# A change to a kernel

A Trainium2 kernel in raw Bass. Each change is traced through the code before it is run; then its result is given, and at the end why.

## The inputs

From the reference program:

~~~python
kernel_name = 'mk_cond_resid_d2_seqx_r2_135c8f'
~~~

The reference program's inputs, by name, type and shape:

~~~text
x: float32 [64, 128, 2048]
itok_B_0_15: int32 [64]
itok_B_78_3631: int32 [64]
L0_cond_weights: float32 [16, 128, 128]
L1_cond_log_dt: float32 [128]
L1_cond_C: float32 [128, 64, 2]
L1_cond_log_A_real: float32 [128, 64]
L1_cond_A_imag: float32 [128, 64]
L1_cond_D: float32 [128]
~~~

## The kernel

This version passes the check below. Parts that the changes do not touch are left out, as marked.

~~~python
import math
from contextlib import ExitStack
import concourse.bass as bass
from concourse import mybir
F32 = mybir.dt.float32
F16 = mybir.dt.float16
I32 = mybir.dt.int32
U8 = mybir.dt.uint8
ALU = mybir.AluOpType
ACT = mybir.ActivationFunctionType
P = 128
NB, H, T = 64, 128, 2048
NC = 16
NM = 64
Q = 256
NJ = T // Q
JJ = 2
NG = NJ // JJ
ROWS = JJ * NB
HT = H // 2
NS = 9
US = 8.0
KS = 256.0
ROUND = 1.5 * 2.0 ** 23
TWO_PI_HI = 6.28125
TWO_PI_LO = 2 * math.pi - TWO_PI_HI
LN2_HI = 0.693359375
LN2_LO = math.log(2.0) - LN2_HI
KROW = 3 * P
MUL, ADD, SUB = ALU.mult, ALU.add, ALU.subtract
TAPS = 30
PIECES = 5
BRIDGE = 9
RUNUP = 20
LENGTHS = 8
TURN = 44
WAVES = 5
XS = 6
STAGES = 4
KEPT, HELD, BOTH = 10, 4, 1
KEPT_PLACES = (8, 9, 4, 5, 6, 7, 0, 1, 2, 3)
SPLIT_FROM = NB - KEPT - HELD
HELD_FROM, BOTH_FROM = NB - HELD, NB - BOTH
RING = 6
EARLY = 16
PAIRS = H // 2
UN = 4
PEELED = 3
LOOPS = (PAIRS - 4 - PEELED + 1) // UN
def ap(t, offset, dims, parts=P, first=0):
    width = 1
    for n in t.shape[1:]:
        width *= n
    return bass.AP(t, offset + first * width, [[width, parts]] + [list(d) for d in dims])
def build(nc, x, cond, length, w_in, log_dt, c_in, log_a, a_im, d_in, out):
    u_dram = nc.dram_tensor("u_scratch", [H, ROWS, NG, Q], F32, kind="Internal")
    k_dram = nc.dram_tensor("k_scratch", [H, 2, KROW], F16, kind="Internal")
    ctx = ExitStack()
    with ctx:
        def sb(name, shape, dt, where=ctx):
            return where.enter_context(nc.sbuf_tensor(name, shape, dt))
        def sem(name):
            return ctx.enter_context(nc.semaphore(name))
        cond_sb = sb("cond_sb", [1, NB], I32)
        len_i = sb("len_i", [P, 1], I32)
        len_f = sb("len_f", [P, NG + 1], F32)
        row_i = sb("row_i", [P, 1], I32)
        row_f = sb("row_f", [P, 1], F32)
        pad = sb("pad", [P, 8], F32)
        d_col = sb("d_col", [P, 1], F32)
        act_in = sb("act_in", [P, 1], F32)
        ident = sb("ident", [P, P], F32)
# ... lines 73 to 80 left out
        w_f = sb("w_f", [P, NC, H], F32, mixing)
        x_f = [sb(f"x_f{i}", [P, T], F32, mixing) for i in range(XS - 2)]
        w_buf = [sb(f"w_buf{i}", [P, H], F32, mixing) for i in range(XS)]
        x_f += [sb(f"x_f{i}", [P, T], F32, mixing) for i in range(XS - 2, XS)]
        stage = [sb(f"stage{i}", [P, JJ, NG, Q], F32, mixing) for i in range(STAGES)]
        mixing.close()
        rows = ExitStack()
        u_row = [sb(f"u_row{i}", [P, 2, NG, Q], F32, rows) for i in range(3)]
        u_t = [sb(f"u_t{i}", [P, 2, 2, 2, NG * ROWS], F16, rows) for i in range(2)]
        sb("rows_pad", [P, (XS - 2) * T + (XS + NC) * H - (3 * 2 * NG * Q + 2 * 4 * NG * ROWS)], F32, rows)
        u_row += [sb("u_row3", [P, 2, NG, Q], F32, rows)]
        u_t += [sb("u_t2", [P, 2, 2, 2, NG * ROWS], F16, rows)]
        kept = [sb(f"kept{i}", [P, NG, Q], F32, rows) for i in range(KEPT)]
        rows.close()
        sb("mixing_bytes", [P, XS * T + (XS + NC) * H + KEPT * NG * Q], F32)
        making = ExitStack()
        waves = sb("waves", [P, 2 * NS + 1, H], F32, making)
# ... lines 98 to 107 left out
        tables = ExitStack()
        st_sb = [sb(f"st_sb{i}", [P, 2, 2, NG * ROWS], F16, tables) for i in range(2)]
        g_x = [sb(f"g_x{i}", [P, 2, Q], F32, tables) for i in range(2)]
        g_y = [sb(f"g_y{i}", [P, 2, Q], F32, tables) for i in range(2)]
        g_sb = [sb(f"g_sb{i}", [P, 2, 2, Q], F16, tables) for i in range(4)]
        gt_sb = [sb(f"gt_sb{i}", [P, 2, 2, 2, P], F16, tables) for i in range(2)]
        lam_sb = [sb(f"lam_sb{i}", [P, 2, 2, 2, NM], F16, tables) for i in range(2)]
        toep = [sb(f"toep{i}", [P, 2, 2, Q], F16, tables) for i in range(4)]
        u_t += [sb("u_t3", [P, 2, 2, 2, NG * ROWS], F16, tables)]
        tables.close()
        sb("making_bytes", [P, 9728 + 2 * NG * Q], F32)
# ... lines 119 to 130 left out
        ring_s = ExitStack()
        ring = [sb(f"ring{i}", [P, NG, Q], F32, ring_s) for i in range(RING)]
        ring_s.close()
        outs = ExitStack()
        x_t = [sb("x_t0", [P, 2, 2, NG * ROWS], F16, outs)]
        o_last = sb("o_sb3", [P, NG, Q], F32, outs)
        x_t += [sb("x_t1", [P, 2, 2, NG * ROWS], F16, outs)]
        o_sb = [sb(f"o_sb{i}", [P, NG, Q], F32, outs) for i in range(3)] + [o_last]
        outs.close()
        sb("shaping_bytes", [P, H * 16 + 256 + NS + 1 + 13 * H + 1 + P + 2 * HT * 16], F32)
        bank = ctx.enter_context(nc.psum_tensor("bank", [P, 8, 512], F32))
        s_in = [sem(f"s_in{i}") for i in range(5)]
        s_const, s_tr, s_dve, s_pool = (sem(n) for n in ("s_const", "s_tr", "s_dve", "s_pool"))
        s_turn, s_wave, s_abs = (sem(n) for n in ("s_turn", "s_wave", "s_abs"))
        s_tab, s_msk, s_zero = (sem(n) for n in ("s_tab", "s_msk", "s_zero"))
        s_km, s_kh, s_kl, s_kd = (sem(n) for n in ("s_km", "s_kh", "s_kl", "s_kd"))
        s_x = [sem(f"s_x{i}") for i in range(XS)]
        s_w = sem("s_w")
        s_mm, s_ev = sem("s_mm"), sem("s_ev")
        s_us = [sem(f"s_us{i}") for i in range(STAGES)]
        s_ring = [sem(f"s_ring{i}") for i in range(RING)]
        s_early, s_late, s_last, s_kept = (sem(n) for n in ("s_early", "s_late", "s_last", "s_kept"))
        s_ev_dve = sem("s_ev_dve")
        s_row = [[sem(f"s_row{i}_{h}") for h in range(2)] for i in range(4)]
        s_store = [sem(f"s_store{i}") for i in range(4)]
        s_t = [sem(f"s_t{i}") for i in range(4)]
        s_ut, s_uh, s_ul = (sem(n) for n in ("s_ut", "s_uh", "s_ul"))
        s_gx, s_gs, s_gh, s_g, s_go, s_lam = (
            sem(n) for n in ("s_gx", "s_gs", "s_gh", "s_g", "s_go", "s_lam"))
        s_gt = [sem(f"s_gt{i}") for i in range(2)]
        s_gturn = sem("s_gturn")
        s_st, s_sth, s_stl = (sem(n) for n in ("s_st", "s_sth", "s_stl"))
        s_xt, s_tz = sem("s_xt"), sem("s_tz")
        s_out, s_y, s_ov = (sem(n) for n in ("s_out", "s_y", "s_ov"))
        block = ctx.enter_context(nc.Block())
        class Chain:
            def __init__(self, eng, s):
                self.eng, self.s, self.n = eng, s, 0
            def __call__(self, ins):
                ins.then_inc(self.s, 1)
                self.n += 1
                self.eng.wait_ge(self.s, self.n)
        def slots(eng, body):
            for c in range(PAIRS + 2):
                body(0, c)
        def has(i, c):
            return not isinstance(i, int) or 0 <= c < PAIRS
        def half_buffer(n, j):
            if n < HELD_FROM:
                return kept[KEPT_PLACES[n - SPLIT_FROM]] if j else ring[(n - SPLIT_FROM) % RING]
            if j:
                return ring[(n - SPLIT_FROM) % RING]
            k = n - HELD_FROM
            t = x_f[XS - HELD // 2 + k // 2]
            return ap(t, k % 2 * NG * Q, [[Q, NG], [1, Q]])
        def split_halves(n):
            return [1] if n < HELD_FROM else [0] if n < BOTH_FROM else [0, 1]
        def wait(eng, s, value):
            if not isinstance(value, int) or value > 0:
                eng.wait_ge(s, value)
        def at(j):
            return (j % NG * JJ + j // NG) * NB
        def state(t, part, j):
            return ap(t, part * NG * ROWS + at(j), [[2 * NG * ROWS, 2], [1, NB]])
        def new_state(j):
            return bank[:, 0:2, at(j - 1):at(j - 1) + NB]
        def store_last(eng, j, v):
            eng.wait_ge(s_ov, 4 * PAIRS - 1 + v)
            dst = bass.AP(out.tensor, (H - 1) * T + j * NG * Q + v * 2 * Q, [[H * T, NB], [1, 2 * Q]])
            eng.dma_start(dst, o_sb[3][j * NB:(j + 1) * NB, 2 * v:2 * v + 2, :].rearrange("p g t -> p (g t)"))\
                .then_inc(s_store[3], 16)
        @block.sync
        def _(sp):
            sp.dma_start(cond_sb[:, :], cond.rearrange("(a b) -> a b", a=1)).then_inc(s_in[3], 16)
            sp.dma_start(w_f[:, :, :], w_in.rearrange("s c d -> c s d")).then_inc(s_in[2], 16)
            def load_x(n):
                wait(sp, s_mm, n - XS + 1)
                sp.dma_start(x_f[n % XS][:, :], x[n, :, :]).then_inc(s_x[n % XS], 16)
            def store_u(n, s):
                dst = bass.AP(u_dram, n * NG * Q, [[ROWS * NG * Q, H], [NB * NG * Q, JJ], [1, NG * Q]])
                sp.dma_start(dst, stage[n % STAGES][:, :, :, :].rearrange("p j a t -> p j (a t)")).then_inc(s, 16)
            def store_half(n, j, first, last, s):
                dst = bass.AP(u_dram, (first * ROWS + j * NB + n) * NG * Q, [[ROWS * NG * Q, last - first], [1, NG * Q]])
                sp.dma_start(dst, half_buffer(n, j)[first:last, :, :].rearrange("p a t -> p (a t)")).then_inc(s, 16)
            load_x(0)
            sp.dma_start(nat[0][:, 0:NM], log_a[:, :]).then_inc(s_in[0], 16)
            sp.dma_start(nat[0][:, NM:P], log_a[:, :]).then_inc(s_in[0], 16)
            sp.dma_start(nat[1][:, 0:NM], a_im[:, :]).then_inc(s_in[0], 16)
            sp.dma_start(nat[1][:, NM:P], a_im[:, :]).then_inc(s_in[0], 16)
            sp.dma_start(nat[2][:, 0:P], c_in.rearrange("h n c -> h (n c)")).then_inc(s_in[0], 16)
            sp.dma_start(nat[2][:, P:2 * P], c_in.rearrange("h n c -> h (n c)")).then_inc(s_in[0], 16)
            sp.dma_start(logs[:, 0, :], log_dt.partition_broadcast(P)).then_inc(s_in[1], 16)
            for n in range(1, XS):
                load_x(n)
            for n in range(NB):
                if 1 <= n <= NB - XS:
                    load_x(n + XS - 1)
                if n == LENGTHS:
                    for j in range(JJ):
                        sp.dma_start(len_i[j * NB:(j + 1) * NB, :], length.rearrange("(b a) -> b a", a=1),
                                     allow_slow_non_contiguous=True).then_inc(s_in[4], 16)
                    sp.dma_start(d_col[:, :], d_in.rearrange("(h a) -> h a", a=1)).then_inc(s_in[4], 16)
                sp.wait_ge(s_ev, 2 * (n + 1) if n < NB - 1 else 2 * NB - 1)
                if n < SPLIT_FROM:
                    store_u(n, s_us[n % STAGES])
                    continue
                for j in range(JJ):
                    if j in split_halves(n):
                        if (n, j) == (NB - 1, 1):
                            sp.wait_ge(s_ev_dve, 1)
                        store_half(n, j, 0, EARLY, s_early)
                for j in range(JJ):
                    if j not in split_halves(n):
                        store_half(n, j, 0, H, s_ring[(n - SPLIT_FROM) % RING])
            def load_u(i, c, h):
                wait(sp, s_ov, 4 * (UN * i + c - 4) + 2 * h + 2)
                sp.dma_start(u_row[c % 4][:, h, :, :].rearrange("p g q -> p (g q)"),
                             bass.AP(u_dram, (2 * (UN * i + c) + h) * (ROWS * NG * Q), [[NG * Q, ROWS], [1, NG * Q]]))\
                    .then_inc(s_row[c % 4][h], 16)
            def load_toeplitz(i, c):
                wait(sp, s_out, 4 * (UN * i + c - 3))
                src = bass.AP(k_dram, (UN * i + c) * (4 * KROW), [[1, P], [KROW, 4], [1, Q]])
                sp.dma_start(toep[c % 4][:, :, :, :].rearrange("p h a t -> p (h a) t"), src)\
                    .then_inc(s_t[c % 4], 16)
            def transpose_g(i, c):
                for lo in (0, NM):
                    sp.dma_start(gt_sb[c % 2][:, :, :, :, lo:lo + NM].rearrange("p h a b m -> p (h a b) m"),
                                 g_sb[c % 4][NM - lo:P - lo, :, :, :].rearrange("p h a t -> p (h a t)"),
                                 transpose=True).then_inc(s_gt[c % 2], 16)
            def store_out(i, c, h):
                o = 2 * (c % 2) + h
                if (c, h) == (PAIRS - 1, 1):
                    for v in range(2):
                        store_last(sp, 0, v)
                    return
                sp.wait_ge(s_ov, 4 * (UN * i + c) + 2 * h + 2)
                for j in range(JJ):
                    dst = bass.AP(out.tensor, (2 * (UN * i + c) + h) * T + j * NG * Q, [[H * T, NB], [1, NG * Q]])
                    sp.dma_start(dst, o_sb[o][j * NB:(j + 1) * NB, :, :].rearrange("p g t -> p (g t)"))\
                        .then_inc(s_store[o], 16)
            for r in range(STAGES):
                sp.wait_ge(s_us[r], 16 * len(range(r, SPLIT_FROM, STAGES)))
            for r in range(RING):
                sp.wait_ge(s_ring[r], 16 * len(range(r, BOTH_FROM - SPLIT_FROM, RING)))
            sp.wait_ge(s_early, 16 * (KEPT + HELD + BOTH))
            load_u(0, 0, 0)
            load_u(0, 0, 1)
            sp.wait_ge(s_kd, 80)
            load_toeplitz(0, 0)
            for h in range(2):
                load_u(0, 1, h)
            load_toeplitz(0, 1)
            def slot(i, c):
                if c == 1:
                    sp.wait_ge(s_late, 16 * HELD)
                if c == EARLY // 2 - 2:
                    sp.wait_ge(s_kept, 16 * KEPT)
                if has(i, c + 2) and c > 0:
                    load_u(i, c + 2, 0)
                if has(i, c + 1) and c > 0:
                    wait(sp, s_st, 7 * (UN * i + c) - 6)
                    sp.sem_inc(s_go, 1)
                    sp.wait_ge(s_g, 4 * (UN * i + c + 2))
                    sp.sem_inc(s_go, 1)
                    transpose_g(i, c + 1)
                if has(i, c - 2):
                    store_out(i, c - 2, 1)
                if c == 0:
                    for n in (NB - 2, NB - 1, NB - 4, NB - 3):
                        store_half(n, 0, EARLY, H, s_late)
                    load_u(i, c + 2, 0)
                if has(i, c + 2):
                    load_u(i, c + 2, 1)
                    load_toeplitz(i, c + 2)
                if c == 0:
                    store_half(NB - 1, 1, EARLY, H, s_last)
                elif c < EARLY // 2 - 2:
                    for n in range(SPLIT_FROM + 2 * c - 2, SPLIT_FROM + 2 * c):
                        store_half(n, 1, EARLY, H, s_kept)
                if has(i, c - 1):
                    store_out(i, c - 1, 0)
# ... lines 312 to 315 left out
        def _(pool):
# ... lines 317 to 337 left out
            PORTIONS = [(h, z) for h in range(2) for z in range(2)]
            def outer(i, c):
                r, n = c % 2, UN * i + c
                wait(pool, s_g, 4 * (n - 1))
                for dst, ta, tb in ((g_x, a_re, b_re), (g_y, a_imt, b_imt)):
# ... lines 343 to 352 left out
            def outer_lo(i, c):
                pool.wait_ge(s_gh, UN * i + c + 1)
                for h, z in PORTIONS:
                    part = slice(z * P, (z + 1) * P)
                    pool.tensor_tensor(out=g_sb[c % 4][:, h, 1, part], in0=g_x[c % 2][:, h, part],
                                       in1=g_sb[c % 4][:, h, 0, part], op=SUB).then_inc(s_g, 1)
            def make_lambda(i, c):
                n = UN * i + c
                wait(pool, s_st, 7 * (n - 1))
                for h, a in PORTIONS:
                    pool.tensor_tensor(out=lam_sb[c % 2][:, h, a, :, :], in0=eyes[:, :, :],
                                       in1=ap(lam_v, 8 * n + 4 * h + 2 * a, [[1, 2], [0, NM]]), op=MUL).then_inc(s_lam, 1)
            def weights(n):
                sel = pool.value_load(cond_sb[0:1, n:n + 1], min_val=0, max_val=NC - 1)
                wait(pool, s_mm, n - XS + 1)
                pool.tensor_tensor(out=w_buf[n % XS][:, :], in0=ap(w_f, sel * H, [[1, H]]), in1=ident[:, :], op=ADD)\
                    .then_inc(s_w, 1)
            do2 = Chain(pool, s_pool)
            pool.wait_ge(s_in[2], 16)
            pool.wait_ge(s_in[3], 16)
            for n in range(NB):
                weights(n)
# ... lines 375 to 382 left out
                if n == TAPS + PIECES + XS:
                    outer_lo(0, 0)
                    outer_lo(0, 1)
                    for k in range(2):
                        pool.wait_ge(s_kl, 2 * k + 2)
                        for part in range(2):
                            dst = bass.AP(k_dram, (2 * HT * k + part) * KROW + P, [[16, 16], [2 * KROW, HT], [1, 16]])
                            pool.dma_start(dst, k_body[k][:, part, :, :]).then_inc(s_kd, 16)
                    pool.wait_ge(s_kl, PIECES)
                    pool.dma_start(k_dram.ap()[:, :, 0:P], k_head[:, :, :]).then_inc(s_kd, 16)
            def slot(i, c):
                if has(i, c + 2):
                    outer(i, c + 2)
                if has(i, c + 1):
                    make_lambda(i, c + 1)
                if has(i, c + 2):
                    outer_lo(i, c + 2)
            slots(pool, slot)
        @block.tensor
        def _(pe):
            pe.wait_ge(s_const, 2)
            for _ in range(RUNUP):
                pe.matmul(bank[:, 0, 0:P], ident[:, :], ident[:, :], start=True, stop=True)
            def taps(piece, b):
                if piece == 0:
                    pe.wait_ge(s_tab, 1)
                if piece < PIECES - 1:
                    for h in range(32):
                        last = pe.matmul(bank[0:16, b, h * 16:(h + 1) * 16], k_lhs[:, 32 * piece + h, :],
                                         b_re[:, 32 * piece + h, :], start=True, stop=True)
                else:
                    last = pe.matmul(bank[:, b, 0:1], c_top[:, :], b_re[:, 0, 0:1], start=True, stop=True)
                last.then_inc(s_km, 1)
            def turned(piece, b):
                c, h = piece // 2, piece % 2
                pe.wait_ge(s_g, 4 * (c + 1))
                for a in range(2):
                    for tb in range(2):
                        k = 2 * a + tb
                        last = pe.matmul(bank[:, b, k * P:(k + 1) * P], g_sb[c][:, h, a, tb * P:(tb + 1) * P],
                                         swap[:, :, :].rearrange("p a m -> p (a m)"), start=True, stop=True)
                last.then_inc(s_gturn, 1)
            for n in range(NB):
                wait(pe, s_ev, 2 * (n - 1))
                if n == 1:
                    pe.wait_ge(s_in[0], 96)
                    srcs = [nat[0][:, 0:P], nat[1][:, 0:P],
                            ap(nat[2], 0, [[P, 2], [2, NM]]), ap(nat[2], 1, [[P, 2], [2, NM]])]
# ... lines 431 to 438 left out
                if 0 <= turn < 4:
                    turned(turn, 4 * (n % 2))
                pe.wait_ge(s_x[n % XS], 16 * (n // XS + 1))
                pe.wait_ge(s_w, n + 1)
                for k in (1, 2, 3, 0):
                    if k == 0 and 0 <= piece < PIECES:
                        pe.wait_ge(s_kl, piece + 1)
                    if k == 0 and 0 <= turn < 4:
                        pe.wait_ge(s_gt[turn // 2], 16 * (turn % 2 + 1))
                    last = pe.matmul(bank[:, 4 * (n % 2) + k, :], w_buf[n % XS][:, :],
                                     x_f[n % XS][:, k * 512:(k + 1) * 512], start=True, stop=True)
                last.then_inc(s_mm, 1)
            def transpose_u(i, c, k):
                q, g, n = k // NG, k % NG, UN * i + c
                if k % 8 == 0:
                    pe.wait_ge(s_row[c % 4][k // 8], 16 * (i + c // 4 + 1))
                if g == 0:
                    wait(pe, s_ul, 4 * n + q - 3)
                h, tb = q // 2, q % 2
                last = pe.transpose(bank[:, 4 + q, g * P:(g + 1) * P],
                                    u_row[c % 4][:, h, g, tb * P:(tb + 1) * P], ident[:, :])
                if g == NG - 1:
                    last.then_inc(s_ut, 1)
            SPLIT = ((0, 0), (1, 0), (0, 1))
            def inputs_to_state(i, c):
                n = UN * i + c
                pe.wait_ge(s_gt[c % 2], 32 * (UN // 2 * i + c // 2 + 1))
                pe.wait_ge(s_ul, 4 * n + 4)
                wait(pe, s_stl, 7 * n)
                for h in range(2):
                    for m, (tb, (a, b)) in enumerate((tb, ab) for tb in range(2) for ab in SPLIT):
                        last = pe.matmul(bank[:, h, 0:(NJ - 1) * NB], gt_sb[c % 2][:, h, a, 1 - tb, :],
                                         u_t[c % 4][:, h, tb, b, 0:(NJ - 1) * NB],
                                         start=(m == 0), stop=(m == 5))
                last.then_inc(s_st, 1)
            def advance(i, c, j):
                n = UN * i + c
                pe.wait_ge(s_lam, 4 * n + 4)
                pe.wait_ge(s_sth, 7 * n + j)
                pe.wait_ge(s_stl, 7 * n + j)
                for h in range(2):
                    for m, (a, b) in enumerate(SPLIT):
                        last = pe.matmul(bank[:, h, at(j):at(j) + NB],
                                         lam_sb[c % 2][:, h, a, :, :].rearrange("p k m -> p (k m)"),
                                         st_sb[c % 2][:, h, b, at(j):at(j) + NB], start=False, stop=(m == 2),
                                         skip_group_check=True)
                last.then_inc(s_st, 1)
            def out_part(i, c, k, between):
                h, gr, n = k // NG, k % NG, UN * i + c
                u, g, t, st = u_t[c % 4], g_sb[c % 4], toep[c % 4], st_sb[c % 2]
                y, col, rows_ = 2 + (k // 2) % 2, (gr % 2) * Q, slice(gr * ROWS, (gr + 1) * ROWS)
                if k == 0:
                    pe.wait_ge(s_tz, n + 1)
                    pe.wait_ge(s_xt, 2 * n + 2)
                if k % 2 == 0:
                    wait(pe, s_y, 4 * n + k // 2 - 1)
                if h == 0:
                    pe.wait_ge(s_sth, 7 * n + NG + gr)
                    pe.wait_ge(s_stl, 7 * n + NG + gr)
                first = True
                for tb in range(2):
                    for a in range(2):
                        for b in range(2 - a):
                            pe.matmul(bank[:, y, col + tb * P + NM:col + Q], u[:, h, tb, a, rows_],
                                      t[:, h, b, NM:Q - tb * P], start=first, stop=False, skip_group_check=True)
                            if first:
                                between(2 * k)
                            first = False
                    for b in range(2):
                        pe.matmul(bank[:, y, col + tb * P:col + tb * P + NM], x_t[c % 2][:, h, tb, rows_],
                                  t[:, h, b, 0:NM], start=False, stop=False, skip_group_check=True)
                for m, (a, b) in enumerate(SPLIT):
                    last = pe.matmul(bank[:, y, col:col + Q], st[:, h, a, gr * ROWS:(gr + 1) * ROWS],
                                     g[:, h, b, :], start=False, stop=(m == 2), skip_group_check=True)
                    if m == 0:
                        between(2 * k + 1)
                if k % 2 == 1:
                    last.then_inc(s_out, 1)
            def work(columns):
                pe.matmul(bank[:, 3, 0:columns], ident[:, :], ap(a_re, 0, [[1, columns]]), start=True, stop=True)
            pe.wait_ge(s_ev, 2 * (NB - 1))
            for _ in range(BRIDGE):
                work(512)
            pe.wait_ge(s_ev, 2 * NB - 1)
            pe.wait_ge(s_ev_dve, 1)
            for k in range(16):
                transpose_u(0, 0, k)
                if k % NG == NG - 1:
                    work(P)
            pe.wait_ge(s_zero, 1)
            def slot(i, c):
                now, before, after = has(i, c), has(i, c - 1), has(i, c + 1)
                def between(k):
                    if after:
                        transpose_u(i, c + 1, k)
                if c == 0:
                    inputs_to_state(i, c)
                    for k in range(8):
                        if 1 <= k <= 6:
                            work(P)
                            work(P)
                            advance(i, c, k)
                        for m in (2 * k - 2, 2 * k - 1) if 1 <= k <= 6 else range(12, 16) if k == 7 else ():
                            between(m)
                    return
                for k in range(8):
                    if k == 2 and now:
                        inputs_to_state(i, c)
                    if before:
                        out_part(i, c - 1, k, between)
                    if now and k >= 2:
                        advance(i, c, k - 1)
            slots(pe, slot)
        @block.scalar
        def _(act):
            act.wait_ge(s_const, 2)
            act.activation(act_in[:, :], ident[:, 0:1], ACT.Copy)
            def waves_of_turns():
                act.wait_ge(s_turn, 1)
                act.activation(waves[:, 0:NS, :], turns, ACT.Sin, scale=6.283185)
                act.activation(waves[:, 2 * NS, :], waves[:, NS, :], ACT.Sin, scale=3.1415925).then_inc(s_abs, 1)
                act.wait_ge(s_abs, 1)
                act.activation(turns, turns, ACT.Abs).then_inc(s_abs, 1)
                act.wait_ge(s_abs, 2)
                act.activation(turns, turns, ACT.Sin, scale=-6.283185, bias=quarter_turn[:, 0:1])\
                    .then_inc(s_wave, 1)
            def taps_hi(piece, b):
                act.wait_ge(s_km, piece + 1)
                half = slice(32 * (piece % 2), 32 * (piece % 2) + 32)
                act.activation(k_body[piece // 2][:, 0, half, :].rearrange("p h a -> p (h a)"),
                               bank[0:16, b, :], ACT.Copy).then_inc(s_kh, 1)
            def g_hi(i, c):
                n = UN * i + c
                act.wait_ge(s_gs, 4 * n + 4)
                wait(act, s_out, 4 * (n - 4))
                act.activation(g_sb[c % 4][:, :, 0, :], g_x[c % 2][:, :, :], ACT.Copy).then_inc(s_gh, 1)
            act.wait_ge(s_const, 12)
            for n in range(NB):
# ... lines 577 to 583 left out
                act.wait_ge(s_mm, n + 1)
                q = n - SPLIT_FROM
                if q < 0:
                    wait(act, s_us[n % STAGES], 16 * (n // STAGES))
                elif q == 0:
                    act.wait_ge(s_kd, 80)
                for j in range(JJ):
                    if q < 0:
                        to = stage[n % STAGES][:, j, :, :]
                    else:
                        to = half_buffer(n, j)
                        if n < HELD_FROM and j == 1 and KEPT_PLACES[q] < 2 * STAGES:
                            r = KEPT_PLACES[q] // 2
                            act.wait_ge(s_us[r], 16 * len(range(r, SPLIT_FROM, STAGES)))
                        if (n, j) == (NB - 1, 1):
                            continue
                        if n >= HELD_FROM or j == 0:
                            if j == (n >= HELD_FROM):
                                wait(act, s_ring[q % RING], 16 * (q // RING))
                    half = bank[:, 4 * (n % 2) + 2 * j:4 * (n % 2) + 2 * j + 2, :]
                    act.activation(to.rearrange("p a (b t) -> p (a b) t", t=P),
                                   half.rearrange("p a (b t) -> p (a b) t", t=P)[:, :, ::-1], ACT.Copy)\
                        .then_inc(s_ev, 1)
                if n == WAVES:
                    waves_of_turns()
# ... lines 609 to 611 left out
            def u_hi(i, c, q):
                n = UN * i + c
                act.wait_ge(s_ut, 4 * n + q + 1)
                if q == 0:
                    wait(act, s_out, 4 * (n - 3))
                act.activation(u_t[c % 4][:, q // 2, q % 2, 0, :], bank[:, 4 + q, :], ACT.Copy, scale=US)\
                    .then_inc(s_uh, 1)
            def fold_toeplitz(i, c):
                act.wait_ge(s_t[c % 4], 16 * (i + c // 4 + 1))
                act.activation(toep[c % 4][0:NM, :, :, 0:NM].rearrange("p h a t -> p (h a) t"),
                               toep[c % 4][NM:P, :, :, 0:NM].rearrange("p h a t -> p (h a) t"), ACT.Copy)\
                    .then_inc(s_tz, 1)
            def state_hi(i, c, j):
                n = UN * i + c
                act.wait_ge(s_st, 7 * n + j)
                if j == 1:
                    wait(act, s_out, 4 * (n - 1))
                act.activation(state(st_sb[c % 2], 0, j), new_state(j), ACT.Copy).then_inc(s_sth, 1)
            def out_evac(i, c, v):
                n = UN * i + c
                o = 2 * (c % 2) + v // 2
                act.wait_ge(s_out, 4 * n + v + 1)
                if v % 2 == 0 and (c >= 2 or not isinstance(i, int)):
                    act.wait_ge(s_store[o], 32 * (UN // 2 * i + c // 2))
                act.activation(o_sb[o][:, 2 * (v % 2):2 * (v % 2) + 2, :].rearrange("p g t -> p (g t)"),
                               bank[:, 2 + v % 2, :], ACT.Copy, scale=1.0 / (US * KS)).then_inc(s_y, 1)
# ... lines 638 to 641 left out
            def slot(i, c):
# ... lines 643 to 646 left out
                for what, of, k in steps if c else first:
                    if (c, what, of, k) == (1, "u", 2, 0):
                        act.wait_ge(s_late, 16 * HELD)
                    if (c, what, of, k) == (2, "o", 1, 2):
                        act.wait_ge(s_last, 16)
# ... lines 652 to 666 left out
        def _(dve):
            do = Chain(dve, s_dve)
            def ts(o, a, s1, s2, op0, op1=None):
                do(dve.tensor_scalar(o, a, s1, s2, op0, op1) if op1 else dve.tensor_scalar(o, a, s1, None, op0))
            def tt(o, a, b, op):
                do(dve.tensor_tensor(out=o, in0=a, in1=b, op=op))
            def stt(o, a, s, b, op0, op1):
                do(dve.scalar_tensor_tensor(out=o, in0=a, scalar=s, in1=b, op0=op0, op1=op1))
            def exponential(o, v, k, r, p, ki):
                ts(r, v, 88.0, -87.0, ALU.min, ALU.max)
                ts(k, r, 1 / math.log(2.0), ROUND, MUL, ADD)
                ts(k, k, ROUND, None, SUB)
                stt(r, k, -LN2_HI, r, MUL, ADD)
                stt(r, k, -LN2_LO, r, MUL, ADD)
                ts(p, r, 1 / 5040, None, MUL)
                for d in (720, 120, 24, 6, 2, 1):
                    stt(p, p, 1 / d, r, ADD, MUL)
                ts(ki, k, 127.0, 2.0 ** 23, ADD, MUL)
                stt(o, p, 1.0, ki.bitcast(F32), ADD, MUL)
            def rsqrt(y, d, t):
                ts(y.bitcast(I32), d.bitcast(I32), -0.5, float(0x5F3759DF), MUL, ADD)
                for _ in range(3):
                    tt(t, y, y, MUL)
                    tt(t, t, d, MUL)
                    ts(t, t, -0.5, 1.5, MUL, ADD)
                    tt(y, y, t, MUL)
            dve.wait_ge(s_tr, 1)
            do(dve.tensor_copy(logs[:, 1, :], bank[:, 4, 0:P]))
            for k, t in enumerate((ai, cr, ci)):
                do(dve.tensor_copy(t[:, :], bank[:, 5 + k, 0:P]))
            dve.wait_ge(s_in[1], 16)
            exponential(exps[:, :, :], logs[:, :, :], *(t[:, :, :] for t in ex), ex_i[:, :, :])
            dt, om, cy, f = exps[:, 0, :], omega[:, :], cycles[:, :], freq[:, :]
# ... lines 700 to 739 left out
            def complex_mul(o_re, o_im, x_re, x_im, y_re, y_im):
                tt(t1, x_re, y_re, MUL)
                tt(t2, x_im, y_im, MUL)
                tt(o_re, t1, t2, SUB)
                tt(t1, x_re, y_im, MUL)
                tt(t2, x_im, y_re, MUL)
                tt(o_im, t1, t2, ADD)
# ... lines 747 to 800 left out
            def product(dst, p1, f1, p2_, f2, op, z0, z, hn):
                for h0 in range(0, H, hn):
                    def v(t, o):
                        return ap(t, h0 * 16 + o, [[16, hn], [1, z]])
                    def fac(t, o):
                        return ap(t, o + h0, [[1, hn], [0, z]])
                    tmp = ap(tmp_t, 0, [[z, hn], [1, z]])
                    tt(v(dst, z0), v(p1, 0), fac(*f1), MUL)
                    tt(tmp, v(p2_, 0), fac(*f2), MUL)
                    tt(v(dst, z0), v(dst, z0), tmp, op)
# ... lines 811 to 817 left out
            for lo, re_at, im_at, sg in ((0, 0, 1, 1.0), (NM, 1, 0, -1.0)):
                part = slice(lo, lo + NM)
                for at, t, s in ((re_at, pw_re, 1.0), (im_at, pw_im, sg)):
                    hi = ap(lam_v, at, [[4, H]], NM, lo)
                    ts(hi, t[part, NS - 1, :], s, None, MUL)
                    stt(ap(lam_v, 2 + at, [[4, H]], NM, lo), t[part, NS - 1, :], s, hi, MUL, SUB)
            dve.sem_inc(s_tab, 1)
            dve.wait_ge(s_in[4], 16 * (JJ + 1))
            do(dve.tensor_copy(len_f[:, NG:NG + 1], len_i[:, :]))
            ts(d_col[:, :], d_col[:, :], KS, KS, MUL, ADD)
            dve.wait_ge(s_msk, 1)
            ts(row_i[:, :], row_i[:, :], NG * Q, None, ALU.bitwise_and)
            do(dve.tensor_copy(row_f[:, :], row_i[:, :]))
            tt(len_f[:, NG:NG + 1], len_f[:, NG:NG + 1], row_f[:, :], SUB)
            for g in range(NG):
                ts(len_f[:, g:g + 1], len_f[:, NG:NG + 1], float(-g * Q), None, ADD)
                ts(mask[:, g, :], mask_i[:, :], len_f[:, g:g + 1], None, ALU.is_ge)
            for piece in range(PIECES - 1):
                dve.wait_ge(s_kh, piece + 1)
# ... lines 837 to 842 left out
            dve.wait_ge(s_km, PIECES)
            tt(k_zero[:, 0:1], bank[:, 4 * ((TAPS + PIECES - 1) % 2), 0:1], d_col[:, :], ADD)
            do(dve.tensor_copy(k_head[:, 0, P - 1:P], k_zero[:, 0:1]))
            tt(k_head[:, 1, P - 1:P], k_zero[:, 0:1], k_head[:, 0, P - 1:P], SUB)
            dve.sem_inc(s_kl, 1)
            dve.wait_ge(s_mm, NB)
            dve.wait_ge(s_ring[(NB - 1 - SPLIT_FROM) % RING], 16 * ((NB - 1 - SPLIT_FROM) // RING))
            dve.tensor_copy(half_buffer(NB - 1, 1).rearrange("p a (b t) -> p (a b) t", t=P),
                            bank[:, 6:8, :].rearrange("p a (b t) -> p (a b) t", t=P)[:, :, ::-1]).then_inc(s_ev_dve, 1)
            def u_lo(i, c, q):
                dve.wait_ge(s_uh, 4 * (UN * i + c) + q + 1)
                t = u_t[c % 4]
                dve.scalar_tensor_tensor(out=t[:, q // 2, q % 2, 1, :], in0=bank[:, 4 + q, :], scalar=US,
                                         in1=t[:, q // 2, q % 2, 0, :], op0=MUL, op1=SUB).then_inc(s_ul, 1)
            def state_lo(i, c, j):
                dve.wait_ge(s_sth, 7 * (UN * i + c) + j)
                dve.tensor_tensor(out=state(st_sb[c % 2], 1, j), in0=new_state(j),
                                  in1=state(st_sb[c % 2], 0, j), op=SUB).then_inc(s_stl, 1)
            def first_half(i, c, part):
                n = UN * i + c
                if part == 0:
                    dve.wait_ge(s_ul, 4 * n + 4)
                    wait(dve, s_out, 4 * (n - 1))
                to = slice(NM, P) if part == 0 else slice(0, NM)
                dve.tensor_copy(x_t[c % 2][to, :, :, :].rearrange("p h b r -> p (h b) r"),
                                u_t[c % 4][NM:P, :, :, part, :].rearrange("p h b r -> p (h b) r")).then_inc(s_xt, 1)
            def overlay(i, c, v):
                dve.wait_ge(s_y, 4 * (UN * i + c) + v + 1)
                at = 4 * (c % 2) + v
                dve.memset(pad[0:1, at:at + 1], 0.0)
                g2 = slice(2 * (v % 2), 2 * (v % 2) + 2)
                dve.copy_predicated(o_sb[2 * (c % 2) + v // 2][:, g2, :].rearrange("p g (b t) -> p (g b) t", t=P),
                                    mask[:, g2, :].rearrange("p g (b t) -> p (g b) t", t=P),
                                    u_row[c % 4][:, v // 2, g2, :].rearrange("p g (b t) -> p (g b) t", t=P)[:, :, ::-1])\
                    .then_inc(s_ov, 1)
            for q in range(3):
                u_lo(0, 0, q)
            first = (("u", 0, 3), ("x", 0, 0), ("x", 0, 1), ("s", 0, 1), ("s", 0, 2), ("s", 0, 3),
                     ("u", 1, 0), ("s", 0, 4), ("s", 0, 5), ("u", 1, 1), ("s", 0, 6), ("u", 1, 2))
            def slot(i, c):
                steps = (("s", c - 1, 7), ("u", c, 3), ("o", c - 2, 3), ("u", c + 1, 0),
                         ("o", c - 1, 0), ("s", c, 1), ("x", c, 0), ("s", c, 2), ("x", c, 1), ("s", c, 3),
                         ("u", c + 1, 1), ("s", c, 4), ("o", c - 1, 1), ("s", c, 5), ("u", c + 1, 2), ("s", c, 6), ("o", c - 1, 2))
                for what, of, k in steps if c else first:
                    if has(i, of):
                        if what == "s":
# ... lines 889 to 891 left out
                        elif what == "x":
                            first_half(i, of, k)
                        else:
                            overlay(i, of, k)
            slots(dve, slot)
_INS = ["x", "itok_B_0_15", "itok_B_78_3631", "L0_cond_weights", "L1_cond_log_dt", "L1_cond_C",
        "L1_cond_log_A_real", "L1_cond_A_imag", "L1_cond_D"]
def kernel(**inputs):
# ... lines 900 to 905 left out
    for name in _INS:
        a = _np.ascontiguousarray(inputs[name])
        arrays[f"in_{name}"] = a
        args.append(nc.dram_tensor(f"in_{name}", a.shape, _mybir.dt.from_np(a.dtype), kind="ExternalInput").ap())
    shape = arrays["in_x"].shape
    args.append(nc.dram_tensor("out_0", shape, _mybir.dt.float32, kind="ExternalOutput").ap())
# ... lines 912 to 915 left out
~~~

## The check

Each version is built for the chip and then run in the instruction-level simulator with its race detector on. The run must end, and the outputs must be finite and agree with the reference within bounds. A version can fail by a data race, a semaphore race, a deadlock, NaN or inf, wrong values, a read of memory that it has not written, or a refusal by the build. The simulator fills memory that was never written with NaN and refuses most reads of bytes that still belong to an earlier tile.

## Change 1, to the kernel above

~~~diff
--- before.py
+++ after.py
@@ -30,7 +30,7 @@
 MUL, ADD, SUB = ALU.mult, ALU.add, ALU.subtract
 TAPS = 30
 PIECES = 5
-BRIDGE = 9
+BRIDGE = 4
 RUNUP = 20
 LENGTHS = 8
 TURN = 44
@@ -150,7 +150,7 @@
         s_us = [sem(f"s_us{i}") for i in range(STAGES)]
         s_ring = [sem(f"s_ring{i}") for i in range(RING)]
         s_early, s_late, s_last, s_kept = (sem(n) for n in ("s_early", "s_late", "s_last", "s_kept"))
-        s_ev_dve = sem("s_ev_dve")
+        s_ev_dve, s_near, s_tail = (sem(n) for n in ("s_ev_dve", "s_near", "s_tail"))
         s_row = [[sem(f"s_row{i}_{h}") for h in range(2)] for i in range(4)]
         s_store = [sem(f"s_store{i}") for i in range(4)]
         s_t = [sem(f"s_t{i}") for i in range(4)]
@@ -222,26 +222,6 @@
             sp.dma_start(logs[:, 0, :], log_dt.partition_broadcast(P)).then_inc(s_in[1], 16)
             for n in range(1, XS):
                 load_x(n)
-            for n in range(NB):
-                if 1 <= n <= NB - XS:
-                    load_x(n + XS - 1)
-                if n == LENGTHS:
-                    for j in range(JJ):
-                        sp.dma_start(len_i[j * NB:(j + 1) * NB, :], length.rearrange("(b a) -> b a", a=1),
-                                     allow_slow_non_contiguous=True).then_inc(s_in[4], 16)
-                    sp.dma_start(d_col[:, :], d_in.rearrange("(h a) -> h a", a=1)).then_inc(s_in[4], 16)
-                sp.wait_ge(s_ev, 2 * (n + 1) if n < NB - 1 else 2 * NB - 1)
-                if n < SPLIT_FROM:
-                    store_u(n, s_us[n % STAGES])
-                    continue
-                for j in range(JJ):
-                    if j in split_halves(n):
-                        if (n, j) == (NB - 1, 1):
-                            sp.wait_ge(s_ev_dve, 1)
-                        store_half(n, j, 0, EARLY, s_early)
-                for j in range(JJ):
-                    if j not in split_halves(n):
-                        store_half(n, j, 0, H, s_ring[(n - SPLIT_FROM) % RING])
             def load_u(i, c, h):
                 wait(sp, s_ov, 4 * (UN * i + c - 4) + 2 * h + 2)
                 sp.dma_start(u_row[c % 4][:, h, :, :].rearrange("p g q -> p (g q)"),
@@ -268,15 +248,54 @@
                     dst = bass.AP(out.tensor, (2 * (UN * i + c) + h) * T + j * NG * Q, [[H * T, NB], [1, NG * Q]])
                     sp.dma_start(dst, o_sb[o][j * NB:(j + 1) * NB, :, :].rearrange("p g t -> p (g t)"))\
                         .then_inc(s_store[o], 16)
-            for r in range(STAGES):
-                sp.wait_ge(s_us[r], 16 * len(range(r, SPLIT_FROM, STAGES)))
+            def first_rows():
+                for r in range(STAGES):
+                    sp.wait_ge(s_us[r], 16 * len(range(r, SPLIT_FROM, STAGES)))
+                for r in range(RING):
+                    sp.wait_ge(s_ring[r], 16 * len(range(r, HELD_FROM - SPLIT_FROM, RING)))
+                sp.wait_ge(s_early, 16 * KEPT)
+                for h in range(2):
+                    for j in range(JJ):
+                        sp.dma_start(u_row[0][j * NB:j * NB + HELD_FROM, h, :, :].rearrange("p g q -> p (g q)"),
+                                     bass.AP(u_dram, (h * ROWS + j * NB) * NG * Q, [[NG * Q, HELD_FROM], [1, NG * Q]]))\
+                            .then_inc(s_row[0][h], 16)
+                sp.wait_ge(s_kd, 80)
+                load_toeplitz(0, 0)
+            def near_rows(n, j):
+                sp.dma_start(u_row[0][j * NB + n:j * NB + n + 1, :, :, :].rearrange("p h g q -> p h (g q)"),
+                             half_buffer(n, j)[0:2, :, :].rearrange("p g q -> p (g q)")).then_inc(s_tail, 16)
+            for n in range(NB):
+                if 1 <= n <= NB - XS:
+                    load_x(n + XS - 1)
+                if n == LENGTHS:
+                    for j in range(JJ):
+                        sp.dma_start(len_i[j * NB:(j + 1) * NB, :], length.rearrange("(b a) -> b a", a=1),
+                                     allow_slow_non_contiguous=True).then_inc(s_in[4], 16)
+                    sp.dma_start(d_col[:, :], d_in.rearrange("(h a) -> h a", a=1)).then_inc(s_in[4], 16)
+                if n == HELD_FROM:
+                    sp.wait_ge(s_w, NB)
+                if n == HELD_FROM + 1:
+                    first_rows()
+                sp.wait_ge(s_ev, 2 * (n + 1) if n < NB - 1 else 2 * NB - 1)
+                if n == NB - 1:
+                    near_rows(n, 0)
+                    sp.wait_ge(s_ev_dve, 1)
+                    near_rows(n, 1)
+                if n < SPLIT_FROM:
+                    store_u(n, s_us[n % STAGES])
+                    continue
+                for j in range(JJ):
+                    if j in split_halves(n):
+                        store_half(n, j, 0, EARLY, s_early if n < HELD_FROM else s_near)
+                for j in range(JJ):
+                    if j not in split_halves(n):
+                        store_half(n, j, 0, H, s_ring[(n - SPLIT_FROM) % RING])
+                if HELD_FROM <= n < NB - 1:
+                    for j in range(JJ):
+                        near_rows(n, j)
             for r in range(RING):
                 sp.wait_ge(s_ring[r], 16 * len(range(r, BOTH_FROM - SPLIT_FROM, RING)))
-            sp.wait_ge(s_early, 16 * (KEPT + HELD + BOTH))
-            load_u(0, 0, 0)
-            load_u(0, 0, 1)
-            sp.wait_ge(s_kd, 80)
-            load_toeplitz(0, 0)
+            sp.wait_ge(s_near, 16 * (HELD + BOTH))
             for h in range(2):
                 load_u(0, 1, h)
             load_toeplitz(0, 1)
@@ -451,7 +470,9 @@
             def transpose_u(i, c, k):
                 q, g, n = k // NG, k % NG, UN * i + c
                 if k % 8 == 0:
-                    pe.wait_ge(s_row[c % 4][k // 8], 16 * (i + c // 4 + 1))
+                    pe.wait_ge(s_row[c % 4][k // 8], 16 * (i + c // 4 + 1 + (c % 4 == 0)))
+                    if (c, k) == (0, 0):
+                        pe.wait_ge(s_tail, 16 * JJ * HELD)
                 if g == 0:
                     wait(pe, s_ul, 4 * n + q - 3)
                 h, tb = q // 2, q % 2
@@ -463,9 +484,9 @@
             def inputs_to_state(i, c):
                 n = UN * i + c
                 pe.wait_ge(s_gt[c % 2], 32 * (UN // 2 * i + c // 2 + 1))
-                pe.wait_ge(s_ul, 4 * n + 4)
                 wait(pe, s_stl, 7 * n)
                 for h in range(2):
+                    pe.wait_ge(s_ul, 4 * n + 2 * h + 2)
                     for m, (tb, (a, b)) in enumerate((tb, ab) for tb in range(2) for ab in SPLIT):
                         last = pe.matmul(bank[:, h, 0:(NJ - 1) * NB], gt_sb[c % 2][:, h, a, 1 - tb, :],
                                          u_t[c % 4][:, h, tb, b, 0:(NJ - 1) * NB],
@@ -483,18 +504,15 @@
                                          st_sb[c % 2][:, h, b, at(j):at(j) + NB], start=False, stop=(m == 2),
                                          skip_group_check=True)
                 last.then_inc(s_st, 1)
-            def out_part(i, c, k, between):
+            def taps_part(i, c, k, between):
                 h, gr, n = k // NG, k % NG, UN * i + c
-                u, g, t, st = u_t[c % 4], g_sb[c % 4], toep[c % 4], st_sb[c % 2]
+                u, t = u_t[c % 4], toep[c % 4]
                 y, col, rows_ = 2 + (k // 2) % 2, (gr % 2) * Q, slice(gr * ROWS, (gr + 1) * ROWS)
                 if k == 0:
                     pe.wait_ge(s_tz, n + 1)
                     pe.wait_ge(s_xt, 2 * n + 2)
                 if k % 2 == 0:
                     wait(pe, s_y, 4 * n + k // 2 - 1)
-                if h == 0:
-                    pe.wait_ge(s_sth, 7 * n + NG + gr)
-                    pe.wait_ge(s_stl, 7 * n + NG + gr)
                 first = True
                 for tb in range(2):
                     for a in range(2):
@@ -507,6 +525,10 @@
                     for b in range(2):
                         pe.matmul(bank[:, y, col + tb * P:col + tb * P + NM], x_t[c % 2][:, h, tb, rows_],
                                   t[:, h, b, 0:NM], start=False, stop=False, skip_group_check=True)
+            def states_part(i, c, k, between):
+                h, gr, n = k // NG, k % NG, UN * i + c
+                g, st = g_sb[c % 4], st_sb[c % 2]
+                y, col = 2 + (k // 2) % 2, (gr % 2) * Q
                 for m, (a, b) in enumerate(SPLIT):
                     last = pe.matmul(bank[:, y, col:col + Q], st[:, h, a, gr * ROWS:(gr + 1) * ROWS],
                                      g[:, h, b, :], start=False, stop=(m == 2), skip_group_check=True)
@@ -514,6 +536,16 @@
                         between(2 * k + 1)
                 if k % 2 == 1:
                     last.then_inc(s_out, 1)
+            def out_part(i, c, k, between):
+                h, gr, n = k // NG, k % NG, UN * i + c
+                if h == 0:
+                    pe.wait_ge(s_sth, 7 * n + NG + gr)
+                    pe.wait_ge(s_stl, 7 * n + NG + gr)
+                if c > 0 or k >= NG:
+                    taps_part(i, c, k, between)
+                else:
+                    between(2 * k)
+                states_part(i, c, k, between)
             def work(columns):
                 pe.matmul(bank[:, 3, 0:columns], ident[:, :], ap(a_re, 0, [[1, columns]]), start=True, stop=True)
             pe.wait_ge(s_ev, 2 * (NB - 1))
@@ -535,8 +567,11 @@
                     inputs_to_state(i, c)
                     for k in range(8):
                         if 1 <= k <= 6:
-                            work(P)
-                            work(P)
+                            if k <= NG:
+                                taps_part(i, c, k - 1, lambda m: None)
+                            else:
+                                work(P)
+                                work(P)
                             advance(i, c, k)
                         for m in (2 * k - 2, 2 * k - 1) if 1 <= k <= 6 else range(12, 16) if k == 7 else ():
                             between(m)
@@ -861,6 +896,8 @@
             def first_half(i, c, part):
                 n = UN * i + c
                 if part == 0:
+                    if n == 0:
+                        dve.wait_ge(s_ring[0], 16 * len(range(0, BOTH_FROM - SPLIT_FROM, RING)))
                     dve.wait_ge(s_ul, 4 * n + 4)
                     wait(dve, s_out, 4 * (n - 1))
                 to = slice(NM, P) if part == 0 else slice(0, NM)
~~~

### Trace

**Step 1. The diff, hunk by hunk.**
- `BRIDGE` 9 to 4: fewer filler matmuls into bank 3.
- New semaphores `s_near`, `s_tail`.
- SP: the store loop moves below the helpers. `first_rows` loads rows 0..59 of each half into `u_row[0]`. `near_rows(n, j)` copies two channels of rows 60..63 from `half_buffer` into `u_row[0]`, counted on `s_tail`. Early stores for n >= 60 count on `s_near`.
- PE `transpose_u`: the `s_row[0]` target gains 16, and `s_tail` >= 128 is added.
- PE `inputs_to_state`: `s_ul` is waited per h.
- PE: `out_part` is split into `taps_part` and `states_part`. In slot 0, `taps_part(0..3)` replaces `work` for k = 1..4 (banks 2 and 3).
- DVE `first_half`: a wait on `s_ring[0]`.

**Step 2. Constants and counts.** NG = 4, SPLIT_FROM = 50, HELD_FROM = 60, BOTH_FROM = 63. `s_early` gets n = 50..59, ten stores, and the wait asks for 160. `s_near` gets j = 0 for 60, 61 and 62 and both halves for 63: five stores against 80. `s_tail` gets 4 rows × 2 halves × 16 = 128. `s_row[0][h]` gets two loads, 32; the load for c = 4 makes 48, and the PE formula gives 32 and 48. The counts agree.

**Step 3. Is `u_row[0]` free when it is first written?** By the printed sizes it lies on `w_f` (2048 floats each; the start of `mixing` is left out). Pool's last reader is `weights(63)`, counted by `s_w` = 64, and SP waits `s_w, NB` at n = 60 before any write there. `weights(63)` needs `s_mm` >= 58, while `load_x(63)` was issued at n = 58, so no cycle forms.

**Step 4. Can `first_rows` wait on a mixed count?** At n = 61, `s_ring[4]` is asked for 16 and may also hold increments from q = 10. ACT waits `s_ring[4]` >= 16 before filling that buffer, and SP stores it only after ACT's `s_ev`, so the first 16 is complete. Rings 0..3 need 32 from q = r and r + 6; q = 12 is not issued yet. Closed.

**Step 5. Ring buffers reused by `outs`.** Each piece is 1024 floats: ring0 = `x_t0`, ring1 = `o_sb3`, ring2 = `x_t1`, ring3..5 = `o_sb0..2`. For `x_t0`, DVE now waits `s_ring[0]` >= 48 (q = 0, 6, 12), and `near_rows(62, 1)` is covered by `s_tail`, then `s_ut`, then `s_ul`. For `o_sb1`, `out_evac(0, 0, 2)` follows PE's `transpose_u(0, 1, ·)`, whose `s_row[1]` load SP issued after all its `s_ring` waits.

**Step 6. The held halves read by `near_rows`.** `half_buffer(60, 0)` is `x_f[4]`, floats 0..1023. `mixing` before `x_f4` is 2048 + 8192 + 768 = 11008 floats. `rows` before `u_row3` is 6144 + 4096 + pad, with pad = 11008 − 10240 = 768, so also 11008. `u_row[3][:, 0]` is therefore exactly the buffer of (60, 0).

Who orders `near_rows(60, 0)`, a read of partitions 0 and 1, before `load_u(0, 3, 0)`, a write of all 128? In SP's slot 1 the code is `sp.wait_ge(s_late, 16 * HELD)` followed at once by `load_u(i, c + 2, 0)`. Its `s_ov` target is 4·(3 − 4) + 2 = −2, so that wait is skipped. The wait on `s_st` comes only afterwards. Slot 0 waits for nothing that helps: `load_toeplitz(0, 2)` has `s_out` target −4. Before that SP waits for `s_ev`, `s_ev_dve`, `s_us`, `s_ring`, `s_early`, `s_kd` and `s_near`, and none counts `near_rows`. Only PE waits for `s_tail`.

**Step 7. Does the shared SP queue supply the order?** The Trainium skill, in "DMA: Bandwidth & Descriptors", says nothing orders DMAs across the 16 engines. It also says a completion is not FIFO per issuing engine. The copy's slowest dims are 2 and 2, so it uses two engines, while the 128-partition load puts partitions 0..3 on engine 0. Partition 1 is thus read by one engine and written by another. `s_late` counts different DMAs. The access pair is unordered.

The second half, `near_rows(61, 0)` against `load_u(0, 3, 1)`, is ordered: SP has by then waited `s_st` >= 1, which follows PE's `s_tail` wait. `u_t2` on `x_f5` is written by ACT only after later `s_ut` values, so it is ordered too.

**Step 8. PSUM in slot 0.** Trips: k = 1 runs taps 0 (bank 2, col 0), k = 2 taps 1 (bank 2, col 256), k = 3 taps 2 (bank 3, col 0), k = 4 taps 3 (bank 3, col 256). Each begins with `start=first`. The Trainium skill's "PSUM — Partial Sum Buffer" says such a start clears the written bits of the whole bank over the quadrants written. Taps 1 therefore clears the bits of taps 0 while that group is still open. In slot 1 `states_part(0)` uses `start=False`, finds clear bits and overwrites, so the taps sum is lost. Taps 3 does the same to taps 2.

In addition, k = 5 and 6 call `work(P)`, which writes `bank[:, 3, 0:128]` with `start=True` over taps 2 and clears the bits of taps 3. Formerly each group ended before the next start in its bank. Outputs of channel 0 would be finite and wrong.

**Step 9. Other places.** In `inputs_to_state`, h = 0 reads q = 0 and 1, covered by `s_ul` 4n + 2; h = 1 reads q = 2 and 3, covered by 4n + 4. In slot 0 `taps_part` waits `s_tz` 1 and `s_xt` 2; DVE's `first` puts both x steps before s1, so no cycle is visible. ACT's step list is left out. `near_rows` pairs a destination of [1, 2, 1024] with a source of [2, 1024]: equal counts, different ranks. Whether the builder objects is not shown.

**Step 10. Weighing.** Two faults stand. The wrong values of step 8 are certain but appear only when outputs are compared. The unordered pair of step 6 exists on every schedule, since no semaphore joins the two DMAs, and a race detector would meet it during the run. The code's own `s_late` wait guards this same buffer between SP DMAs, but not the new reader. The forecast is a data race, with wrong values as the alternative.

Verdict before the run: it fails with a data race (chance of passing: 3 in 100).

### Result

The version passed the check.

## Why change 1 passed

A near version failed with a data race:

~~~text
RaceCondition: Single-core race (core 0)
WRITE(x_t0) without proper synchronization with prior op READ(ring0) that updates s_ring0 to 48, but this WRITE only waited on s_ring0 >= 32. The prior op is SDMA packets on HWDGE queue of SP (qSPDynamicHW) engines 0,1,2,3,4,5,6,7,8,9,10,11,12,13,14,15 (#160 on engine 0).
Prior Instruction I-346 :  SP DMACopy out=[dt.float32@u_scratch_set+129024:[[131072, 128], [1, 1024]]] in=[dt.float32@ring0_set:[[1024, 128], [1, 1024]]] queue=qSPDynamicHW mode=Copy oob_is_err=True cce_op=AluOpType.bypass single_packet=False ant_dge_precooked=True  update:S[s_ring0]+=16
[cut]
~~~

From that version to this one:

~~~diff
--- before.py
+++ after.py
@@ -897,4 +897,6 @@
                 n = UN * i + c
                 if part == 0:
+                    if n == 0:
+                        dve.wait_ge(s_ring[0], 16 * len(range(0, BOTH_FROM - SPLIT_FROM, RING)))
                     dve.wait_ge(s_ul, 4 * n + 4)
                     wait(dve, s_out, 4 * (n - 1))
~~~

The near version shows the easiest break. `x_t0` reuses the bytes of `ring0`. The named read is the store to `u_scratch` at offset 129024 = 126 × 1024, which is row 64 + 62, half 1 of n = 62 (q = 12). It is the third store on `s_ring[0]`, after q = 0 and 6.

Before the change, every load of `u_row[0]` followed SP's full `s_ring` waits, so the path through PE, ACT and DVE carried that order. `first_rows` issues those loads at n = 61, when `s_ring[0]` can only be asked for 32. The added `dve.wait_ge(s_ring[0], ...)` asks for 16 × 3 = 48 before the first write of `x_t0`. The message gives this rule: an update to 48 against a wait on 32.

The suspected pair on `x_f[4]` is likely closed by `sp.wait_ge(s_late, 16 * HELD)`. The four `s_late` stores follow `near_rows(60, 0)` on the SP queue. Each spans 112 partitions, so k = 16. The DMA page says each increment lands only after earlier writes of its engine, and that a later descriptor's completion implies earlier reads there have finished. `s_tail` copies use two engines, so they could not cover the 16-engine `ring0` store.

The trace in hindsight. Step 7 failed. It took step 6's "none counts `near_rows`" to mean unordered and dismissed `s_late` because it "counts different DMAs". The page's strongly ordered increment was not applied. `store_half(n, 0, EARLY, H, s_late)` covers `H - EARLY` = 112 rows, a multiple of 16, on every engine and after the copy. Waiting for all 64 therefore covers engines 0 and 1. Step 6's claim that nothing helps falls with it, as does step 10's ranking. By the same rule the `s_near` wait that step 6 lists as no help already covers the copy: the stores for n = 61 to 63 follow `near_rows(60, 0)` on the queue and span 16 partitions each, so all 16 engines. Step 5 named the real danger and its line correctly.

The fault of step 8 is still in the passing version. `work(P)` at k = 5 and 6 writes bank 3, columns 0 to 127, over taps 2, and the second start in each bank clears open bits. By the printed code and the PSUM page, channel 0 loses tap sums. The forecast that the check would reject this was wrong. It concerns one channel of 128, and the bounds are not printed, so why it was accepted is not shown. Its effect on a chip was not run.

To carry over. When a load is moved ahead of the waits that used to precede it, recount every reuse of a buffer that relied on them. Before calling two DMAs of one queue unordered, check whether a later, fully awaited DMA uses every engine of the earlier one.
